# A change to a kernel

A Trainium2 kernel in raw Bass. Each change is traced through the code before it is run; then its result is given, and at the end why.

## The inputs

From the reference program:

~~~python
kernel_name = 'mk_seq_preln_d2_jaxref_r8_3889a9'
~~~

The reference program's inputs, by name, type and shape:

~~~text
L0_attn_x: float32 [4, 512, 256]
L0_attn_w_project: float32 [768, 256]
L0_attn_w_out: float32 [256, 256]
L0_ffn_router_w: float32 [2048, 256]
L0_ffn_router_b: float32 [2048]
L0_ffn_expert_w: float32 [8, 256, 256]
L0_ffn_expert_b: float32 [8, 256]
L1_attn_w_qkv: float32 [3072, 256]
L1_attn_w_proj: float32 [256, 2048]
L1_ffn_gate_W_packed: int32 [2048, 128]
L1_ffn_gate_scales: float32 [2048, 8]
L1_ffn_up_W_packed: int32 [2048, 128]
L1_ffn_up_scales: float32 [2048, 8]
L1_ffn_down_W_packed: int32 [256, 1024]
L1_ffn_down_scales: float32 [256, 64]
~~~

## The kernel

This version passes the check below. Parts that the changes do not touch are left out, as marked.

~~~python
from contextlib import ExitStack
from itertools import chain, islice
import numpy as np
import concourse.bass as bass
from concourse import mybir
F32 = mybir.dt.float32
F32R = mybir.dt.float32r
BF16 = mybir.dt.bfloat16
I32 = mybir.dt.int32
ALU = mybir.AluOpType
ACT = mybir.ActivationFunctionType
AX_X = mybir.AxisListType.X
P = 128
B = 4
S = 512
D = 256
KC = D // P
G = S // P
BANK = 512
EPS = 1e-5
class Store:
    def __init__(self, nc, stack):
        self.nc, self.stack = nc, stack
    def sb(self, name, shape, dt, side="left"):
        return self.stack.enter_context(self.nc.sbuf_tensor(name, shape, dt, side=side))
    def sem(self, name):
        return self.stack.enter_context(self.nc.semaphore(name))
def reach(eng, sem, value):
    if not (isinstance(value, int) and value <= 0):
        eng.wait_ge(sem, value)
def wait_alone(eng, sem, value, passed):
    eng.wait_ge(sem, value)
    eng.sem_inc(passed, 1)
# ... lines 34 to 46 left out
E = 8
EO = E * D
# ... lines 49 to 58 left out
class Dequant:
    def __init__(self, st, stage, passed_sp, tag):
        self.passed_sp = passed_sp
        words = stage[:, :, :].rearrange("p a n -> p (a n)").bitcast(I32)
# ... lines 63 to 67 left out
        self.load = [st.sem(f"load_unit{n}_{tag}") for n in (0, 1)]
        self.step = st.sem(f"dequant_{tag}")
    def fetch(self, sp, n, parity, w, s):
        if not isinstance(n, int) or n >= 2:
            wait_alone(sp, self.step, DQ * (n - 1), self.passed_sp)
        sp.dma_start(self.packed[parity], w).then_inc(self.load[parity], 16)
        for k in range(8):
            rows = self.scales[parity][16 * k:16 * (k + 1), :]
            sp.dma_start(rows, s[k:k + 1, :].to_broadcast([16, UC])).then_inc(self.load[parity], 16)
    def pieces(self, dve, n, parity, use, w_lo, w_hi):
        p, mag, code = self.packed[parity], self.mag[:, :, :], self.code
        s = self.scales[parity].rearrange("p (o n) -> p o n", o=1).to_broadcast([P, 2, UC])
        def made(k, ins):
            def piece():
                reach(dve, self.step, DQ * n + k)
                if k == 0:
                    dve.wait_ge(self.load[parity], 16 * 9 * (use + 1))
# ... lines 85 to 87 left out
        return [made(k, ins) for k, ins in enumerate([
# ... lines 89 to 96 left out
            lambda: dve.tensor_tensor(i32, i32, self.sign, ALU.bitwise_xor),
            lambda: dve.tensor_scalar(w_hi, mag, 0.5, None, ALU.mult),
            lambda: dve.scalar_tensor_tensor(w_lo, mag, 0.5, w_hi, ALU.mult, ALU.subtract),
        ])]
H0 = 16
HD0 = D // H0
HG = 4
# ... lines 104 to 110 stand in the diff
    return [
        [(a, 3, k) for k in range(4)],
        [(b, 3, k) for k in range(4)],
        [(a, 2, k) for k in range(3)] + [(a, 0, 0)],
        [(b, 2, k) for k in range(3)] + [(b, 0, 0)],
        [(a, 1, 0), (a, 1, 1), (b, 1, 0), (b, 1, 1)],
# ... lines 117 to 123 stand in the diff
        return work[:1] + [("turn", g)] + work[1:]
    m = max_work(2)
    prepared = m[:2] + PREPARE[:2] + m[2:3] + PREPARE[2:4] + m[3:4] + PREPARE[4:] + m[4:5]
    before = [] if first else [("proj", 0), ("proj", 1)]
    return [
        [("v", 0), ("v", 1), ("turn", 1)] + (m + before if last else prepared + before[:1] + m[5:8] + before[1:] + m[8:]),
        behind_turn(2, max_work(3)),
# ... lines 131 to 133 left out
def in_group(work, den, projects):
    cut = [0] + [round(len(work) * f) for f in (.1, .3, .4, .6, .7, .9, 1)]
    w = [[("work", x) for x in work[a:b]] for a, b in zip(cut, cut[1:])]
    norm = [("norm", q) for q in range(G)] if den else []
# ... lines 138 to 146 left out
def layer0_attention(nc, glob, A):
    X, ps, ident, identb = glob["X"], glob["ps"], glob["ident"], glob["identb"]
    passed_dve, passed_pool, passed_sp = glob["passed"]
    scratch_q, scratch_k = glob["scratch_q"], glob["scratch_k"]
    with ExitStack() as stack:
        st = Store(nc, stack)
        w_f = st.sb("w0_f", [P, KC, 3 * D], F32)
        w_hi = st.sb("w0_hi", [P, KC, 3 * D], BF16)
# ... lines 155 to 160 stand in the diff
        rstd = st.sb("rstd0", [P, G], F32)
        half = st.sb("half0", [P, G], F32)
        xn = st.sb("xn0", [P, G, D], F32)
        xT_hi = st.sb("xT0_hi", [P, KC, S], BF16)
        xT_lo = st.sb("xT0_lo", [P, KC, S], BF16)
        qk_hi = st.sb("qk_hi", [P, 4, S], BF16)
        qk_lo = st.sb("qk_lo", [P, 4, S], BF16)
        qs = st.sb("qs", [SHIFT + 2, H0, S], BF16)
        ks = st.sb("ks", [SHIFT + 2, H0, S], BF16)
        v = st.sb("v0", [P, G, H0, HB], F32)
        bm = st.sb("bm", [P, H0 // 2, 20], F32)
        mx = st.sb("mx", [P, H0, G], F32)
        mt_hi = st.sb("mt_hi", [HG * G, P], BF16)
        mt_lo = st.sb("mt_lo", [HG * G, P], BF16)
        pt = [st.sb(f"pt{k}", [P, HG, S - P * k], F32) for k in range(G)]
        o_raw = st.sb("o_raw", [P, S], F32)
        rec = st.sb("rec0", [P, S], F32)
        oT = st.sb("oT", [P, NG, S], F32)
        EQ = EO // B
        w_next = st.sb("w_next0", [P, 2, KC, EQ], F32)
        b_next = st.sb("b_next", [2, EQ], F32)
        b_part = st.sb("b_part", [2, 3, EQ], BF16)
        quarters = [(w[:, :, :].rearrange("p c (q n) -> p q c n", q=B)) for w in
                    (glob["rw_hi"], glob["rw_lo"], glob["ew_hi"], glob["ew_lo"])]
        b3_q = glob["stage"][:, :, :].rearrange("r m (q n) -> r q m n", q=B)
        load_next, load_b, s_next, s_b3 = st.sem("load_next0"), st.sem("load_b0"), st.sem("next0"), st.sem("b3")
        NEXT = 9
        STACKED = 16 * 8
        rows_set = st.sem("rows_set")
        x_first, x_rest = st.sem("x_first"), st.sem("x_rest")
        load, load_wo = st.sem("load0"), st.sem("load0_wo")
        const, const_v = st.sem("const0"), st.sem("const0v")
# ... lines 193 to 199 stand in the diff
        s_raw, s_den, s_rec, s_oT = st.sem("raw0"), st.sem("den0"), st.sem("rec0s"), st.sem("oT0")
        MAXB, STB, PVB, SELB = (0, 1), (2, 4), 6, 7
        BATCH_WORK = sum(map(len, bank_work(False, False)))
        def bank(n, width=BANK, off=0):
            return ps[:, n * BANK + off:n * BANK + off + width]
        ST_UNITS = [(0, (0, 1)), (0, (2, 3)), (1, (0, 1)), (1, (2, 3)), (2, (0, 1, 2, 3)), (3, (0, 1, 2, 3))]
# ... lines 206 to 209 left out
        def schedule(b, first, last):
            n = len(START) if first else len(START) - 2 + BATCH_WORK * b
            odd = len(START) % 2
            for g, work in enumerate(bank_work(first, last)):
                yield g, in_group(work, not (first and g == 0), g == 0 and not (first or last)), n, odd
                n, odd = n + len(work), (odd + len(work)) % 2
        LAST_WORK = len(START) - 2 + BATCH_WORK * (B - 1) + sum(map(len, bank_work(False, True)))
        assert BATCH_WORK % 2 == 0, "a batch's work starts in the same bank"
        def all_batches(eng, batch):
            batch(0, True, False)
# ... lines 220 to 225 stand in the diff
                for b in range(B):
                    sp.dma_start(X[:, b, :, :], A["x"][b].rearrange("(g p) d -> p g d", p=P)).then_inc(
                        x_rest if b else x_first, 16)
                    if b:
                        continue
                    sp.dma_start(w_f[:, :, :], A["w_project"].rearrange("(c p) n -> p c n", p=P)).then_inc(load, 16)
                sp.wait_ge(const_v, 1)
# ... lines 233 to 257 stand in the diff
                        sp.dma_start(
# ... lines 259 to 267 stand in the diff
                    for n, name in enumerate(("router_w", "expert_w")):
                        sp.dma_start(w_next[:, n, :, :], A[name].rearrange("(c p) (q n) -> q p c n", p=P, q=B)[b]
                                     ).then_inc(load_next, 16)
                    for n, name in enumerate(("router_b", "expert_b")):
                        sp.dma_start(b_next[n:n + 1, :], A[name].rearrange("o (q n) -> q o n", q=B)[b]
                                     ).then_inc(load_b, 16)
                    for g, order, n, odd in schedule(b, first, last):
                        work = [x for kind, x in order if kind == "work"]
                        if not (last and g == NG - 1):
                            g_next = (g + 1) % NG
# ... lines 278 to 284 stand in the diff
                        wait_alone(sp, rows_set, E + 1, passed_sp)
                    for part in range(3):
                        for m in range(2):
                            sp.dma_start(b3_q[part:part + 1, b, m, :], b_part[m:m + 1, part, :]).then_inc(s_b3, 16)
                all_batches(sp, batch)
# ... lines 290 to 302 stand in the diff
                                   in_=sel[:, :].rearrange("p (h r) -> p h r", r=HB),
                                   compare_op=ALU.not_equal, fill=1.0, base=-HD0,
                                   pattern=[[-HB, HG], [0, HB]], channel_multiplier=1).then_inc(const, 1)
                def split_next(b):
                    def after(n, ins):
                        def piece():
# ... lines 309 to 321 left out
                    return [
# ... lines 323 to 325 left out
                        after(1, lambda: pool.tensor_tensor(r_lo, w_next[:, 0, :, :], r_hi.bitcast(F32), ALU.subtract)),
                        after(2, lambda: pool.tensor_tensor(e_lo, w_next[:, 1, :, :], e_hi, ALU.subtract)),
                        after(3, lambda: pool.tensor_tensor(b_next[:, :], b_next[:, :], b_part[:, 0, :], ALU.subtract)),
                        after(6, lambda: pool.tensor_copy(b_part[:, 1, :], b_next[:, :])),
                        after(7, lambda: pool.tensor_tensor(b_next[:, :], b_next[:, :], b_part[:, 1, :], ALU.subtract)),
                        after(8, lambda: pool.tensor_copy(b_part[:, 2, :], b_next[:, :])),
                    ]
                def root(b):
                    wait_alone(pool, s_mv, G * b + G, passed_pool)
                    pool.tensor_scalar(rstd[:, :], mv[:, :, 1], EPS, None, ALU.add).then_inc(s_rstd, 1)
                    wait_alone(pool, s_rstd, 2 * b + 1, passed_pool)
# ... lines 337 to 347 stand in the diff
                        root(b + 1)
                    for g in range(NG):
                        for u, (kt, heads) in enumerate(ST_UNITS):
                            wait_alone(pool, s_exp, 6 * (NG * b + g) + u + 1, passed_pool)
                            t = pt[kt][:, heads[0]:heads[-1] + 1, 0:P]
                            pool.affine_select(out=t, in_=t, compare_op=ALU.is_ge, fill=0.0, base=0,
                                               pattern=[[0, len(heads)], [1, P]],
                                               channel_multiplier=-1).then_inc(s_msk, 1)
                            if g and u % 2:
                                more()
# ... lines 358 to 368 stand in the diff
                        for a, b_ in ((0, 0), (0, 1), (1, 0)):
                            mm = pe.matmul(out, lhs[a](c), rhs[b_](c), start=(n == 0), stop=(n == 3 * KC - 1))
                            n += 1
                    return mm
                def x_transposed(b, c, out):
                    pe.wait_ge(s_xn, G * b + G)
                    for g in range(G):
                        mm = pe.transpose(out(P, P * g), xn[:, g, P * c:P * (c + 1)], ident[:, :])
                    return mm
                def queries_keys(b, m, out):
                    pe.wait_ge(s_xhi, 2 * b + 2)
                    pe.wait_ge(s_xlo, 2 * b + 2)
                    return three(out(), [lambda c: w_hi[:, c, P * m:P * (m + 1)], lambda c: w_lo[:, c, P * m:P * (m + 1)]],
                                 [lambda c: xT_hi[:, c, :], lambda c: xT_lo[:, c, :]])
                def value_rows(half_, out):
                    for t in (2 * half_, 2 * half_ + 1):
                        mm = three(out(D, D * (t % 2)),
                                   [lambda c: xT_hi[:, c, P * t:P * (t + 1)], lambda c: xT_lo[:, c, P * t:P * (t + 1)]],
                                   [lambda c: w_hi[:, c, 2 * D:], lambda c: w_lo[:, c, 2 * D:]])
                    return mm
                def max_scores(b, g, i, o):
                    if i == 0:
                        pe.wait_ge(s_stk[g], STACKED * (b + 1))
                    blocks = max_units(2 * g + i // 5)[i % 5]
                    i = 0
                    while i < 4:
# ... lines 395 to 398 left out
                        pe.matmul(ps[:, o + P * i:o + P * (i + w)], qs[0:SHIFT, h, P * j:P * (j + 1)],
                                  ks[0:SHIFT, h, P * k0:P * (k0 + w)], start=(i == 0), stop=False, skip_group_check=True)
# ... lines 401 to 404 left out
                def projection(b, half_, out):
                    pe.wait_ge(s_oT, NG * b + NG)
                    for t in (2 * half_, 2 * half_ + 1):
                        for g in range(NG):
                            mm = pe.matmul(out(D, D * (t % 2)), oT[:, g, P * t:P * (t + 1)], wo[:, g, :],
                                           start=(g == 0), stop=(g == NG - 1))
                    return mm
                def turn_max(t, g, out):
                    pe.wait_ge(s_mx, t + 1)
                    return pe.transpose(out(P)[0:HG * G, :],
                                        mx[:, HG * g:HG * (g + 1), :].rearrange("p h j -> p (h j)"), ident[:, :])
                def work(b, n, parity, kind, arg, ahead, t_next=0):
                    reach(pe, s_taken, n - 1)
                    def out(width=BANK, off=0):
                        return bank(MAXB[parity], width, off)
                    mm = {
                        "xT": lambda: x_transposed(ahead, arg, out),
                        "qk": lambda: queries_keys(ahead, arg, out),
                        "v": lambda: value_rows(arg, out),
                        "max": lambda: max_scores(b if arg[0] >= 2 else ahead, arg[0], arg[1], MAXB[parity] * BANK),
                        "turn": lambda: turn_max(t_next, arg, out),
                        "proj": lambda: projection(b - 1, arg, out),
                    }[kind]()
                    mm.then_inc(s_work, 1)
                def score_unit(b, g, u):
                    kt, heads = ST_UNITS[u]
                    t = NG * b + g
                    if u == 0:
                        pe.wait_ge(s_shift, 32 * t + 32)
                    reach(pe, s_exp, 6 * t + u - 1)
                    for i, h in enumerate(heads):
                        c, w = st_col(u, i)
                        h += HG * g
                        mm = pe.matmul(ps[:, c:c + w], ks[:, h, P * kt:P * (kt + 1)], qs[:, h, P * kt:],
                                       start=True, stop=True, skip_group_check=True)
                    mm.then_inc(s_st, 1)
                def values(b, g, kt, values_taken):
                    t = NG * b + g
                    pe.wait_ge(s_msk, 6 * t + (2, 4, 5, 6)[kt])
                    if kt == 0:
                        reach(pe, s_raw, t)
                        if g == 0:
                            pe.wait_ge(s_taken, values_taken)
                    for h in range(HG):
                        mm = pe.matmul(ps[HB * h:HB * (h + 1), PVB * BANK + P * kt:(PVB + 1) * BANK],
                                       v[:, kt, HG * g + h, :], pt[kt][:, h, :],
                                       start=(kt == 0), stop=(kt == G - 1), skip_group_check=True)
                    mm.then_inc(s_pv, 1)
                def denominators(t):
                    pe.wait_ge(s_raw, t + 1)
# ... lines 455 to 463 stand in the diff
                        for kind, arg in order:
                            if kind == "score":
                                score_unit(b, g, arg)
                            elif kind == "den":
                                denominators(t - 1)
                            elif kind == "values":
                                values(b, g, arg, first_n + 2)
                            elif kind == "work":
                                work(b, n + i, (odd + i) % 2, *arg, b + 1, t + 1)
                                i += 1
                all_batches(pe, batch)
                denominators(NG * B - 1)
                for t in range(2):
                    work(B, LAST_WORK + t, (LAST_WORK + t) % 2, "proj", t, None)
            @block.scalar
# ... lines 479 to 496 stand in the diff
                    reach(act, s_pv, G * (t - 1) + kt + 1)
                    c, w = st_col(u, 0)
                    per = BANK // w
                    src = ps[:, c:c + len(heads) // per * BANK].rearrange(
                        "p (h q) -> p h q", h=len(heads))[:, :, 0:w]
                    act.activation(pt[kt][:, heads[0]:heads[-1] + 1, :], src, ACT.Exp).then_inc(s_exp, 1)
                def batch(b, first, last):
                    for g, order, n, odd in schedule(b, first, last):
                        i = 0
                        for kind, arg in order:
                            if kind == "score":
                                exponentials(b, g, arg)
                            elif kind == "work":
                                take(b + 1, n + i, (odd + i) % 2, *arg)
                                i += 1
                        t = NG * b + g
                        act.wait_ge(s_pv, G * t + G)
                        reach(act, s_oT, t)
# ... lines 515 to 517 left out
            def _(dve):
                def statistics(b):
                    dve.wait_ge(*((x_first, 16) if isinstance(b, int) and b == 0 else (x_rest, 16 * (B - 1))))
                    for g in range(G):
                        dve.bn_stats(stats[:, g, :], X[:, b, g, :]).then_inc(s_stat, 1)
                    for g in range(G):
                        wait_alone(dve, s_stat, G * b + g + 1, passed_dve)
                        dve.bn_aggr(mv[:, g, :], stats[:, g, :]).then_inc(s_mv, 1)
                dve.memset(wo[:, :, :], 0.0).then_inc(const_v, 1)
                dve.memset(v[:, :, :, :], 0.0).then_inc(const_v, 1)
# ... lines 528 to 536 stand in the diff
                        dve.tensor_scalar(xn[:, g, :], X[:, b, g, :], mv[:, g, 0:1], rstd[:, g:g + 1],
                                          ALU.subtract, ALU.mult).then_inc(s_xn, 1)
                def take(b, n, parity, kind, arg, ahead, t_next=0):
                    src = bank(MAXB[parity])
                    if kind == "xT":
                        dve.wait_ge(s_xhi, 2 * ahead + arg + 1)
# ... lines 543 to 549 stand in the diff
                        dve.wait_ge(s_work, n + 1)
                        ins = dve.tensor_copy(v[:, 2 * arg:2 * arg + 2, :, 0:HD0],
                                              src.rearrange("p (t h d) -> p t h d", t=2, d=HD0))
                    elif kind == "turn":
                        dve.wait_ge(s_work, n + 1)
                        reach(dve, s_shift, 32 * t_next)
                        dve.tensor_scalar(mt_hi[:, :], src[0:HG * G, 0:P], -1.0, None, ALU.mult).then_inc(s_mthi, 1)
                        dve.wait_ge(s_mthi, t_next + 1)
                        ins = dve.scalar_tensor_tensor(mt_lo[:, :], src[0:HG * G, 0:P], -1.0, mt_hi[:, :], ALU.mult,
                                                       ALU.subtract)
                    elif kind == "proj":
                        dve.wait_ge(s_work, n + 1)
                        xr = X[:, b - 1, 2 * arg:2 * arg + 2, :]
                        ins = dve.tensor_tensor(xr, src.rearrange("p (t n) -> p t n", t=2), xr, ALU.add)
                    else:
                        g, i = arg
# ... lines 566 to 568 left out
                    ins.then_inc(s_taken, 1)
                    if kind == "xT":
                        dve.wait_ge(s_taken, n + 1)
                        dve.sem_inc(s_xlo, 1)
                    if kind == "max" and arg[1] == 9:
                        row_max(arg[0], n)
                def row_max(g, n):
                    pr = slice(2 * g, 2 * g + 2)
                    dve.wait_ge(s_taken, n + 1)
                    m4 = mx[:, HG * g:HG * (g + 1), :].rearrange("p (r h) j -> p r h j", h=2)
# ... lines 579 to 581 left out
                    dve.tensor_reduce(m4[:, :, :, 1], bm[:, pr, 16:20].rearrange("p r (h k) -> p r h k", h=2), AX_X, ALU.max)
                    dve.tensor_copy(m4[:, :, :, 0], bm[:, pr, 8:16].rearrange("p r (h k) -> p r h k", h=2)[:, :, :, 3])\
                       .then_inc(s_mx, 1)
                def normalise(t, g, q):
                    dve.wait_ge(s_den, t + 1)
                    dve.reciprocal(rec[:, P * q:P * (q + 1)], bank(SELB, P, P * q)).then_inc(s_rec, 1)
                    if q == G - 1:
# ... lines 589 to 594 stand in the diff
                    if not last:
                        statistics(b + 1)
                    for g, order, n, odd in schedule(b, first, last):
                        i = 0
                        for kind, arg in order:
                            if kind == "norm":
                                normalise(NG * b + g - 1, (g - 1) % NG, arg)
                            elif kind == "work":
                                take(b, n + i, (odd + i) % 2, *arg, b + 1, NG * b + g + 1)
# ... lines 604 to 607 left out
                for q in range(G):
                    normalise(NG * B - 1, NG - 1, q)
# ... lines 610 to 613 left out
ZERO_STEP = 2.0 ** -100
# ... lines 615 to 621 left out
def layer0_mixture(nc, glob, A):
    X, ps, ident = glob["X"], glob["ps"], glob["ident"]
    passed_dve, passed_pool, _ = glob["passed"]
    with ExitStack() as stack:
        st = Store(nc, stack)
        rw_hi, rw_lo, ew_hi, ew_lo = (glob[n] for n in ("rw_hi", "rw_lo", "ew_hi", "ew_lo"))
        b3 = glob["stage"][0:4, :, :]
        q_next = st.sb("q_next", [P, KC, NW // B], F32)
        p_next = st.sb("p_next", [P, H1 // B, D], F32)
        wq_q = [w[:, :, :].rearrange("p c (q n) -> p q c n", q=B) for w in (glob["wq_hi"], glob["wq_lo"])]
        wp_q = [w[:, :, :].rearrange("p (q h) n -> p q h n", q=B) for w in (glob["wp_hi"], glob["wp_lo"])]
        ones4 = st.sb("ones4", [4, P], BF16)
        ties = st.sb("ties", [P, E, P], BF16)
        mag = st.sb("mag_logits", [P, E, D], BF16)
# ... lines 636 to 639 left out
        xn = st.sb("xn1", [P, 4, D], F32)
        xr_hi = st.sb("xr_hi", [P, KC, S], F32R)
        xr_lo = st.sb("xr_lo", [P, KC, S], F32R)
        xf = st.sb("xf", [P, KC, S], F32)
        xb_hi = [st.sb(f"xb_hi{n}", [P, KC, P], BF16) for n in range(2)]
        xb_lo = [st.sb(f"xb_lo{n}", [P, KC, P], BF16) for n in range(2)]
        lg = [st.sb(f"lg{n}", [P, E, D], F32) for n in range(2)]
        far, wt = st.sb("far", [P, E, D], F32), st.sb("wt", [P, E, D], F32)
        s4, h4 = st.sb("s4", [P, 4, D], F32), st.sb("h4", [P, 4, D], F32)
        h2, a2, c2 = (st.sb(n, [P, 2, D], F32) for n in ("h2", "a2", "c2"))
        m1, n1, c1, m2, both, mid = (st.sb(n, [P, D], F32) for n in ("m1", "n1", "c1", "m2", "both", "mid"))
        cw = [st.sb(f"cw{n}", [P, E], F32) for n in range(2)]
        load_next, s_next, const = st.sem("load_next1"), st.sem("next1"), st.sem("const1")
# ... lines 653 to 664 left out
        def over_experts(a, experts=E):
            return a[:, :].rearrange("p (o n) -> p o n", o=1).to_broadcast([P, experts, D])
        def all_batches(eng, batch):
            batch(0, True, False)
            with eng.Fori(1, B - 1) as b:
# ... lines 670 to 674 left out
        with nc.Block() as block:
            @block.sync
            def _(sp):
                def batch(b, first, last):
                    reach(sp, s_next, NEXT * b)
                    sp.dma_start(q_next[:, :, :], A["w_qkv"].rearrange("(c p) (q n) -> q p c n", p=P, q=B)[b]
                                 ).then_inc(load_next, 16)
                    sp.dma_start(p_next[:, :, :], A["w_proj"].rearrange("(q h p) n -> q p h n", p=P, q=B)[b]
                                 ).then_inc(load_next, 16)
                all_batches(sp, batch)
            @block.gpsimd
            def _(pool):
                pool.memset(half[:, :], -0.5).then_inc(const, 1)
                pool.memset(ones4[:, :], 1.0).then_inc(const, 1)
                for e in range(E):
                    pool.tensor_scalar(ties[:, e, :], glob["identb"][:, :], tie_break(e), None, ALU.mult).then_inc(const, 1)
                def split_next(b, k):
                    wait_alone(pool, s_next_hi, 2 * b + k + 1, passed_pool)
                    w, (hi, lo) = ((q_next, wq_q), (p_next, wp_q))[k]
                    pool.tensor_tensor(lo[:, b], w[:, :, :], hi[:, b], ALU.subtract).then_inc(s_next, 1)
                def tile_low(n, t):
                    wait_alone(pool, s_xbhi, n + 1, passed_pool)
                    pool.tensor_tensor(xb_lo[t % 2][:, :, :], xf[:, :, P * t:P * (t + 1)], xb_hi[t % 2][:, :, :],
                                       ALU.subtract).then_inc(s_xblo, 1)
                def from_middle(n, t):
                    wait_alone(pool, s_top, TOP * n + TOP, passed_pool)
                    if not isinstance(n, int) or n:
                        wait_alone(pool, s_cw, E * n, passed_pool)
                    pool.tensor_tensor(wt[:, :, :], lg[t % 2][:, :, :], over_experts(mid), ALU.subtract).then_inc(s_mid, 1)
# ... lines 704 to 717 left out
            def _(pe):
                pe.wait_ge(const, 2 + E)
                def products(out, x_hi, x_lo, w_hi, w_lo, cols, bias):
                    pe.matmul(out, ones4[:, :], bias, start=True, stop=False)
                    for c in range(KC):
                        pe.matmul(out, x_hi(c), w_hi[:, c, cols], start=False, stop=False)
                        pe.matmul(out, x_hi(c), w_lo[:, c, cols], start=False, stop=False)
                        mm = pe.matmul(out, x_lo(c), w_hi[:, c, cols], start=False, stop=(c == KC - 1))
                    return mm
                def x_transposed(b):
                    pe.wait_ge(s_xn, 4 * b + 4)
                    reach(pe, s_lg, NU * 4 * b)
                    for c in range(KC):
# ... lines 731 to 733 left out
                def router(b, n, t):
# ... lines 735 to 737 left out
                    tok = slice(P * t, P * (t + 1))
                    for u in range(NU):
                        reach(pe, s_lg, NU * (n - 1) + u + 1)
                        cols = slice(BANK * u, BANK * (u + 1))
                        products(bank(u), lambda c: xr_hi[:, c, tok], lambda c: xr_lo[:, c, tok], rw_hi, rw_lo, cols,
                                 b3[:, 0, cols]).then_inc(s_rt, 1)
                    for u in range(NU):
                        pe.wait_ge(s_abs, NU * n + u + 1)
                        for e in (2 * u, 2 * u + 1):
                            mm = pe.matmul(bank(u, D, D * (e % 2)), ties[:, e, :], mag[:, e, :], start=False, stop=True,
                                           skip_group_check=True)
                        mm.then_inc(s_pert, 1)
                def experts(n, t):
                    pe.wait_ge(s_xbhi, n + 1)
                    pe.wait_ge(s_xblo, n + 1)
                    for u in range(NU):
                        reach(pe, s_c, E * (n - 1) + 2 * (u + 1))
                        cols = slice(BANK * u, BANK * (u + 1))
# ... lines 756 to 768 left out
            def _(act):
                def x_parts(b):
                    reach(act, s_xblo, 4 * b)
                    for c in range(KC):
# ... lines 773 to 775 left out
                def tile_high(b, n, t):
                    act.wait_ge(s_xhi, 4 * b + 4)
                    reach(act, s_u, NU * (n - 1))
                    act.activation(xb_hi[t % 2][:, :, :], xf[:, :, P * t:P * (t + 1)], ACT.Copy).then_inc(s_xbhi, 1)
                def logits(n, t):
# ... lines 781 to 784 left out
                    for u in range(NU):
                        act.wait_ge(s_pert, NU * n + u + 1)
                        if u == 0:
                            reach(act, s_mid, n - 1)
                            reach(act, s_far, n - 1)
# ... lines 790 to 813 left out
            def _(dve):
                dve.wait_ge(const, 2)
# ... lines 816 to 821 left out
                def normalised(b):
                    dve.wait_ge(s_rstd, 2 * b + 2)
                    for j in range(4):
                        dve.tensor_scalar(xn[:, j, :], X[:, b, j, :], mv[:, j, 0:1], rstd[:, j:j + 1],
                                          ALU.subtract, ALU.mult).then_inc(s_xn, 1)
                def x_low(b):
                    for c in range(KC):
                        dve.wait_ge(s_xhi, 4 * b + 2 * c + 2)
                        dve.tensor_tensor(xr_lo[:, c, :], xf[:, c, :], xr_hi[:, c, :].bitcast(F32), ALU.subtract).then_inc(s_xlo, 1)
# ... lines 831 to 858 left out
                def from_second(n, t):
                    dve.tensor_tensor(far[:, :, :], lg[t % 2][:, :, :], over_experts(m2), ALU.subtract).then_inc(s_far, 1)
                def token_weights(n, t):
                    dve.wait_ge(s_far, n + 1)
                    dve.wait_ge(s_wt, n + 1)
                    for e in range(E):
                        dve.scalar_tensor_tensor(wt[:, e, :], far[:, e, :], 0.0, wt[:, e, :], ALU.is_ge, ALU.mult,
                                                 accum_out=cw[t % 2][:, e:e + 1]).then_inc(s_cw, 1)
                def weigh(b, n, t):
                    c_t = cw[t % 2]
                    dve.wait_ge(s_cw, E * n + E)
                    x = X[:, b, t, :]
                    for u in range(NU):
                        dve.wait_ge(s_u, NU * n + u + 1)
                        for e in (0, 1):
                            dve.scalar_tensor_tensor(x, bank(4 + u, D, D * e), c_t[:, 2 * u + e:2 * u + e + 1], x,
                                                     ALU.mult, ALU.add).then_inc(s_c, 1)
                            dve.wait_ge(s_c, E * n + 2 * u + e + 1)
# ... lines 877 to 901 left out
def layer1_attention(nc, glob, A):
    X, ps, ident = glob["X"], glob["ps"], glob["ident"]
    passed_dve, passed_pool, passed_sp = glob["passed"]
    with ExitStack() as stack:
        st = Store(nc, stack)
# ... lines 907 to 937 left out
        const, const_v = st.sem("const2"), st.sem("const2v")
        s_stat, s_mv, s_rstd = st.sem("stat2"), st.sem("mv2s"), st.sem("rstd2s")
        s_xn, s_tp, s_xhi, s_xlo = st.sem("xn2s"), st.sem("tp2"), st.sem("xhi2"), st.sem("xlo2")
        s_qk, s_qkhi, s_qklo = st.sem("qk1"), st.sem("qk1hi"), st.sem("qk1lo")
# ... lines 942 to 957 left out
        with nc.Block() as block:
# ... lines 959 to 968 left out
            def _(pool):
                pool.memset(half[:, :], -0.5).then_inc(const, 1)
                pool.memset(mask[:, :], -1.0e30).then_inc(const, 1)
                for m in range(P // 8):
                    pool.wait_ge(const, 2 + m)
                    mk = mask[:, :].rearrange("p (b q) -> p b q", q=8)
                    pool.affine_select(out=mk, in_=mk, compare_op=ALU.not_equal, fill=0.0, base=-8 * m,
                                       pattern=[[0, 4], [-1, 8]], channel_multiplier=1).then_inc(const, 1)
# ... lines 977 to 980 left out
            def _(pe):
                pe.wait_ge(const, 2 + P // 8)
# ... lines 983 to 996 left out
                def queries_keys(g, tiles):
                    pe.wait_ge(s_xhi, 2 * g + 2)
                    pe.wait_ge(s_xlo, 2 * g + 2)
                    for m in tiles:
# ... lines 1001 to 1005 left out
                        three(bank(m % 2),
                              [lambda c: wq_hi[:, c, w:w + P], lambda c: wq_lo[:, c, w:w + P]],
                              [lambda c: xT_hi[:, c, :], lambda c: xT_lo[:, c, :]], KC).then_inc(s_qk, 1)
                def values(g):
                    reach(pe, s_res, 2 * g)
                    for j in range(NB):
                        wv = [w[:, :, :].rearrange("p c (k n) -> p c k n", k=KV)[:, :, :, (HQ + 1) * HD1:]
                              for w in (wq_hi, wq_lo)]
                        three(bank(4 + j).rearrange("p (k n) -> p k n", k=KV),
                              [lambda c: xT_hi[:, c, P * j:P * (j + 1)], lambda c: xT_lo[:, c, P * j:P * (j + 1)]],
                              [lambda c: wv[0][:, c, :, :], lambda c: wv[1][:, c, :, :]], KC).then_inc(s_v, 1)
# ... lines 1017 to 1052 left out
                pe.wait_ge(const_v, 2)
# ... lines 1054 to 1065 left out
            def _(act):
# ... lines 1067 to 1072 left out
                def queries_keys_high(g, tiles):
                    for m in tiles:
                        act.wait_ge(s_qk, NM * g + m + 1)
                        act.activation(qk_hi[:, m // (HQ + 1), m % (HQ + 1), :], bank(m % 2),
                                       ACT.Copy).then_inc(s_qkhi, 1)
# ... lines 1078 to 1108 left out
            def _(dve):
                def softmax_a(g, j):
# ... lines 1111 to 1124 left out
                    dve.tensor_tensor(s[:, :, :], s[:, :, :],
                                      m[:, :].rearrange("p (h o) -> p h o", o=1).to_broadcast([P, H1, T8]),
                                      ALU.subtract).then_inc(s_sma, 1)
                    yield
                def softmax_b(g, j):
# ... lines 1130 to 1143 left out
                    for o in range(OC):
                        rows = slice(T8 * o, T8 * (o + 1))
                        dve.transpose(pT[j % 2][rows, :, o, :],
                                      s[rows, :, :].rearrange("p (k h) q -> p k (h q)", k=KV)).then_inc(s_smb, 1)
                        yield
                def outputs_lo(g, j):
                    n = NB * g + j
                    for k in range(KV):
                        dve.wait_ge(s_ohi, KV * n + k + 1)
                        dve.tensor_tensor(o_tile(oT_lo, j, k), bank(4 + k).rearrange("p (n q) -> p n q", q=T8),
                                          o_tile(oT_hi, j, k), ALU.subtract).then_inc(s_olo, 1)
                        yield
                def queries_keys_low(g):
                    for m in range(NM):
                        dve.wait_ge(s_qkhi, NM * g + m + 1)
                        k, h = m // (HQ + 1), m % (HQ + 1)
                        dve.tensor_tensor(qk_lo[:, k, h, :], bank(m % 2), qk_hi[:, k, h, :],
                                          ALU.subtract).then_inc(s_qklo, 1)
# ... lines 1162 to 1168 left out
                def normalised(g):
                    dve.wait_ge(s_rstd, 2 * g + 2)
                    for b in range(B):
                        dve.tensor_scalar(xn[:, b, :], X[:, b, g, :], mv[:, b, 0:1], rstd[:, b:b + 1],
                                          ALU.subtract, ALU.mult).then_inc(s_xn, 1)
                def x_low(g):
                    for c in range(KC):
                        dve.wait_ge(s_xhi, 2 * g + c + 1)
                        dve.tensor_tensor(xT_lo[:, c, :].rearrange("p (o b q) -> p b o q", b=B, q=8),
                                          bank(4 + c).rearrange("p (b o q) -> p b o q", b=B, q=8),
                                          xT_hi[:, c, :].rearrange("p (o b q) -> p b o q", b=B, q=8),
                                          ALU.subtract).then_inc(s_xlo, 1)
                statistics(0)
                for n in range(2):
                    dve.memset(pT[n][:, :, :, :], 0.0).then_inc(const_v, 1)
# ... lines 1184 to 1216 left out
def layer1_mlp(nc, glob, A):
    X, ps, ident = glob["X"], glob["ps"], glob["ident"]
    passed_dve, passed_pool, passed_sp = glob["passed"]
    with ExitStack() as stack:
        st = Store(nc, stack)
        w_hi = [glob[n] for n in ("gate_hi", "up_hi", "ew_hi")]
        w_lo = [glob[n] for n in ("gate_lo", "up_lo", "ew_lo")]
# ... lines 1224 to 1237 left out
        const = st.sem("const3")
# ... lines 1239 to 1251 left out
        with nc.Block() as block:
# ... lines 1253 to 1257 left out
            def _(pool):
                pool.memset(half[:, :], -0.5).then_inc(const, 1)
# ... lines 1260 to 1263 left out
            def _(pe):
                pe.wait_ge(const, 1)
# ... lines 1266 to 1347 left out
            def _(dve):
# ... lines 1349 to 1354 left out
                def normalised(b):
                    dve.wait_ge(s_rstd, 2 * b + 2)
                    for t in range(4):
                        dve.tensor_scalar(xn[:, t, :], X[:, b, t, :], mv[:, t, 0:1], rstd[:, t:t + 1],
                                          ALU.subtract, ALU.mult).then_inc(s_xn, 1)
                def x_low(b):
                    for c in range(2):
                        dve.wait_ge(s_xhi, 2 * b + c + 1)
                        dve.tensor_tensor(xT_lo[:, c, :], bank(2 * XPAIR + c), xT_hi[:, c, :], ALU.subtract).then_inc(s_xlo, 1)
# ... lines 1364 to 1374 left out
                def low(n, m):
                    dve.wait_ge(s_ihi, n + 1)
                    reach(dve, s_dn, n - 1)
                    dve.tensor_tensor(it_lo[m % 2][:, :], it[m % 2][:, :], it_hi[m % 2][:, :], ALU.subtract).then_inc(s_ilo, 1)
# ... lines 1379 to 1411 left out
def build(nc, A, out, phases=(1, 2, 3, 4)):
    with ExitStack() as stack:
        st = Store(nc, stack)
# ... lines 1415 to 1421 left out
        glob = {
            "passed": [st.sem(f"passed_{n}") for n in ("dve", "pool", "sp")],
            "rw_hi": layer0.sb("rw_hi", [P, KC, EO], F32R, "right"), "rw_lo": layer0.sb("rw_lo", [P, KC, EO], F32R, "right"),
            "ew_hi": st.sb("ew_hi", [P, KC, EO], BF16), "ew_lo": st.sb("ew_lo", [P, KC, EO], BF16),
            "stage": st.sb("stage", [P, 2, EO], BF16),
            "X": X, "ps": ps, "ident": ident, "identb": identb,
            "scratch_q": nc.dram_tensor("scratch_q", [2, D, S], BF16, kind="Internal").ap(),
            "scratch_k": nc.dram_tensor("scratch_k", [2, D, S], BF16, kind="Internal").ap(),
# ... lines 1430 to 1454 left out
        with nc.Block() as block:
            @block.sync
            def _(sp):
                for b in range(B):
                    sp.dma_start(out[b].rearrange("(g p) d -> p g d", p=P), X[:, b, :, :]).then_inc(stored, 16)
                sp.wait_ge(stored, 16 * B)
def layouts(L0_attn_x, L0_attn_w_project, L0_attn_w_out, L0_ffn_router_w, L0_ffn_router_b, L0_ffn_expert_w,
            L0_ffn_expert_b, L1_attn_w_qkv, L1_attn_w_proj, L1_ffn_gate_W_packed, L1_ffn_gate_scales,
            L1_ffn_up_W_packed, L1_ffn_up_scales, L1_ffn_down_W_packed, L1_ffn_down_scales):
    E, O = L0_ffn_expert_b.shape
# ... lines 1465 to 1495 left out
~~~

## The check

Each version is built for the chip and then run in the instruction-level simulator with its race detector on. The run must end, and the outputs must be finite and agree with the reference within bounds. A version can fail by a data race, a semaphore race, a deadlock, NaN or inf, wrong values, a read of memory that it has not written, or a refusal by the build. The simulator fills memory that was never written with NaN and refuses most reads of bytes that still belong to an earlier tile.

## Change 1, to the kernel above

~~~diff
--- before.py
+++ after.py
@@ -104,7 +104,7 @@
 NG = H0 // HG
 HB = 32
 STK = 4 * HD0
-SHIFT = 96
+SHIFT = STK
 NEG = -3.0e38
 def max_units(pair):
     a, b = 2 * pair, 2 * pair + 1
@@ -117,7 +117,7 @@
     ]
 def max_work(g):
     return [("max", (g, n)) for n in range(10)]
-PREPARE = [("xT", 0), ("xT", 1), ("qk", 0), ("qk", 1), ("qk", 2), ("qk", 3)]
+PREPARE = [("xT", 0), ("xT", 1), ("qk", 0), ("qk", 2), ("qk", 1), ("qk", 3)]
 START = PREPARE + max_work(0) + max_work(1)[:2] + [("turn", 0)] + max_work(1)[2:]
 def bank_work(first, last):
     def behind_turn(g, work):
@@ -155,6 +155,7 @@
         w_lo = st.sb("w0_lo", [P, KC, 3 * D], BF16)
         wo = st.sb("wo0", [P, NG, D], F32)
         maskneg = st.sb("maskneg", [P, P], BF16)
+        ones_row = st.sb("ones_row", [H0 * G, P], BF16)
         sel = st.sb("sel0", [P, P], F32)
         stats = st.sb("stats0", [P, G, 6], F32)
         mv = st.sb("mv0", [P, G, 2], F32)
@@ -193,7 +194,8 @@
         wsplit_hi, wsplit_lo = st.sem("wsplit0_hi"), st.sem("wsplit0_lo")
         s_stat, s_mv, s_rstd = st.sem("stat0"), st.sem("mv0s"), st.sem("rstd0s")
         s_xn, s_xhi, s_xlo, s_qkhi = st.sem("xn0s"), st.sem("xhi0"), st.sem("xlo0"), st.sem("qkhi")
-        s_scr, s_stk = st.sem("scr"), [st.sem(f"stack{g}") for g in range(NG)]
+        s_scr, s_stk = [st.sem(f"scr{n}") for n in (0, 1)], [st.sem(f"stack{g}") for g in range(NG)]
+        s_ones = st.sem("ones_rows")
         s_work, s_taken, s_mx = st.sem("bank_work"), st.sem("bank_taken"), st.sem("row_max")
         s_mthi, s_shift = st.sem("mthi"), st.sem("shift")
         s_st, s_exp, s_msk, s_pv = st.sem("scoreT"), st.sem("expd"), st.sem("masked"), st.sem("pv0")
@@ -220,6 +222,14 @@
             with eng.Fori(1, B - 1) as b:
                 batch(b, False, False)
             batch(B - 1, False, True)
+        def stack_rows(eng, g, which):
+            heads = slice(HG * g, HG * (g + 1))
+            for n in which:
+                scr, dst, hi_lo_rows = ((scratch_q, qs, ((0, 2), (1, 3))), (scratch_k, ks, ((0, 1), (2, 3))))[n]
+                for part, rows in enumerate(hi_lo_rows):
+                    for r in rows:
+                        eng.dma_start(dst[HD0 * r:HD0 * (r + 1), heads, :],
+                                      scr[part].rearrange("(h d) t -> d h t", d=HD0)[:, heads, :]).then_inc(s_stk[g], 16)
         with nc.Block() as block:
             @block.sync
             def _(sp):
@@ -233,25 +243,19 @@
                 for h in range(HG):
                     sp.dma_start(wo[HB * h:HB * h + HD0, :, :],
                                  A["w_out"].rearrange("(g i d) n -> i d g n", i=HG, d=HD0)[h]).then_inc(load_wo, 16)
-                def copy_parts(b, qk_work):
-                    for g in range(NG):
+                def copy_parts(b, qk_work, half_):
+                    for g in (2 * half_, 2 * half_ + 1):
                         if not (isinstance(b, int) and b == 0):
                             wait_alone(sp, s_stk[g], STACKED * b, passed_sp)
                     for n, scr in enumerate((scratch_q, scratch_k)):
+                        m = 2 * n + half_
+                        sp.wait_ge(s_taken, qk_work[m] + 1)
                         for part, buf in enumerate((qk_hi, qk_lo)):
-                            sp.wait_ge(s_taken, qk_work[2 * n + 1] + 1)
-                            sp.dma_start(scr[part].rearrange("(m p) t -> p m t", p=P),
-                                         buf[:, 2 * n:2 * n + 2, :]).then_inc(s_scr, 16)
-                    wait_alone(sp, s_scr, 64 * b + 64, passed_sp)
+                            sp.dma_start(scr[part, P * half_:P * (half_ + 1), :], buf[:, m, :]).then_inc(s_scr[half_], 16)
                 def stack_group(b, g):
+                    wait_alone(sp, s_scr[g // 2], 64 * b + 64, passed_sp)
                     reach(sp, s_st, 6 * (NG * (b - 1) + g + 1))
-                    heads = slice(HG * g, HG * (g + 1))
-                    for scr, dst, hi_lo_rows in ((scratch_q, qs, ((0, 2), (1, 3))), (scratch_k, ks, ((0, 1), (2, 3)))):
-                        for part, rows in enumerate(hi_lo_rows):
-                            for r in rows:
-                                sp.dma_start(dst[HD0 * r:HD0 * (r + 1), heads, :],
-                                             scr[part].rearrange("(h d) t -> d h t", d=HD0)[:, heads, :]
-                                             ).then_inc(s_stk[g], 16)
+                    stack_rows(sp, g, (0, 1))
                 def shift_group(t, g, turned):
                     for part, (buf, done, count) in enumerate(((mt_hi, s_mthi, t + 1), (mt_lo, s_taken, turned + 1))):
                         sp.wait_ge(done, count)
@@ -259,9 +263,15 @@
                             qs[SHIFT + part:SHIFT + part + 1, HG * g:HG * (g + 1), :].rearrange(
                                 "o h (j q) -> o (h j) q", q=P),
                             buf[:, :]).then_inc(s_shift, 16)
-                copy_parts(0, [START.index(("qk", m)) for m in range(4)])
-                for g in range(NG):
-                    stack_group(0, g)
+                sp.wait_ge(const, 1)
+                for r in (SHIFT, SHIFT + 1):
+                    sp.dma_start(ks[r:r + 1, :, :].rearrange("o h (j q) -> o (h j) q", q=P), ones_row[:, :]
+                                 ).then_inc(s_ones, 16)
+                for half_ in range(2):
+                    copy_parts(0, [START.index(("qk", m)) for m in range(4)], half_)
+                    wait_alone(sp, s_scr[half_], 64, passed_sp)
+                    for g in (2 * half_, 2 * half_ + 1):
+                        stack_rows(sp, g, (0,))
                 shift_group(0, 0, START.index(("turn", 0)))
                 def batch(b, first, last):
                     reach(sp, s_next, NEXT * b)
@@ -278,7 +288,8 @@
                             shift_group(NG * b + g + 1, g_next, n + work.index(("turn", g_next)))
                         if not last:
                             if g == 0:
-                                copy_parts(b + 1, [n + work.index(("qk", m)) for m in range(4)])
+                                for half_ in range(2):
+                                    copy_parts(b + 1, [n + work.index(("qk", m)) for m in range(4)], half_)
                             stack_group(b + 1, g)
                     wait_alone(sp, s_next, NEXT * b + NEXT, passed_sp)
                     if first:
@@ -290,13 +301,11 @@
                 sp.wait_ge(s_b3, 96 * B)
             @block.gpsimd
             def _(pool):
-                for e in range(E):
-                    pool.memset(glob["stage"][0:4, 0, D * e:D * (e + 1)], -e * ZERO_STEP).then_inc(rows_set, 1)
-                pool.memset(glob["stage"][0:4, 1, :], 0.0).then_inc(rows_set, 1)
+                pool.memset(ones_row[:, :], 1.0).then_inc(const, 1)
                 pool.memset(half[:, :], -0.5).then_inc(const, 1)
                 pool.memset(maskneg[:, :], 0.0).then_inc(const, 1)
                 pool.memset(sel[:, :], 0.0).then_inc(const, 1)
-                pool.wait_ge(const, 3)
+                pool.wait_ge(const, 4)
                 pool.affine_select(out=maskneg[:, :], in_=maskneg[:, :], compare_op=ALU.is_ge, fill=NEG, base=0,
                                    pattern=[[-1, P]], channel_multiplier=1).then_inc(const, 1)
                 pool.affine_select(out=sel[:, :].rearrange("p (h r) -> p h r", r=HB),
@@ -337,11 +346,9 @@
                     pool.tensor_tensor(rstd[:, :], rstd[:, :], half[:, :], ALU.pow).then_inc(s_rstd, 1)
                 root(0)
                 pool.wait_ge(s_rstd, 2)
-                pool.memset(ks[SHIFT:SHIFT + 2, :, :], 1.0).then_inc(const, 1)
-                pool.wait_ge(const, 6)
-                pool.memset(ks[STK:SHIFT, :, :], 0.0).then_inc(const, 1)
-                pool.wait_ge(const, 7)
-                pool.memset(qs[STK:SHIFT, :, :], 0.0).then_inc(const, 1)
+                for e in range(E):
+                    pool.memset(glob["stage"][0:4, 0, D * e:D * (e + 1)], -e * ZERO_STEP).then_inc(rows_set, 1)
+                pool.memset(glob["stage"][0:4, 1, :], 0.0).then_inc(rows_set, 1)
                 def batch(b, first, last):
                     more = work_between(split_next(b))
                     if not last:
@@ -358,11 +365,7 @@
                 all_batches(pool, batch)
             @block.tensor
             def _(pe):
-                pe.wait_ge(wsplit_hi, 1)
-                pe.wait_ge(wsplit_lo, 1)
-                pe.wait_ge(const, 5)
-                pe.wait_ge(const_v, 3)
-                pe.wait_ge(load_wo, 16 * HG)
+                pe.wait_ge(const, 6)
                 def three(out, lhs, rhs):
                     n = 0
                     for c in range(KC):
@@ -455,9 +458,13 @@
                     reach(pe, s_rec, G * t)
                     pe.matmul(bank(SELB), sel[:, :], o_raw[:, :], start=True, stop=True).then_inc(s_den, 1)
                 for n, (kind, arg) in enumerate(START):
-                    if n == len(PREPARE):
-                        pe.wait_ge(const, 8)
+                    if n == KC:
+                        pe.wait_ge(wsplit_hi, 1)
+                        pe.wait_ge(wsplit_lo, 1)
                     work(0, n, n % 2, kind, arg, 0)
+                pe.wait_ge(s_ones, 32)
+                pe.wait_ge(const_v, 3)
+                pe.wait_ge(load_wo, 16 * HG)
                 def batch(b, first, last):
                     for g, order, n, odd in schedule(b, first, last):
                         t, i, first_n = NG * b + g, 0, n
@@ -479,18 +486,21 @@
             def _(act):
                 act.wait_ge(load, 16)
                 act.activation(w_hi[:, :, :], w_f[:, :, :], ACT.Copy).then_inc(wsplit_hi, 1)
-                act.wait_ge(const_v, 3)
                 def take(b, n, parity, kind, arg):
                     if kind == "xT":
                         act.wait_ge(s_work, n + 1)
                         act.activation(xT_hi[:, arg, :], bank(MAXB[parity]), ACT.Copy).then_inc(s_xhi, 1)
                     if kind == "qk":
                         act.wait_ge(s_work, n + 1)
-                        reach(act, s_scr, 64 * b)
+                        reach(act, s_scr[arg % 2], 64 * b)
                         act.activation(qk_hi[:, arg, :], bank(MAXB[parity]), ACT.Copy,
                                        scale=(HD0 ** -0.5 if arg < 2 else 1.0)).then_inc(s_qkhi, 1)
                 for n, (kind, arg) in enumerate(START):
                     take(0, n, n % 2, kind, arg)
+                for half_ in range(2):
+                    act.wait_ge(s_scr[half_], 64)
+                    for g in (2 * half_, 2 * half_ + 1):
+                        stack_rows(act, g, (1,))
                 def exponentials(b, g, u):
                     t, (kt, heads) = NG * b + g, ST_UNITS[u]
                     act.wait_ge(s_st, 6 * t + u + 1)
@@ -528,9 +538,6 @@
                 dve.wait_ge(const_v, 2)
                 dve.memset(v[:, :, :, HD0:HD0 + 1], 1.0).then_inc(const_v, 1)
                 statistics(0)
-                dve.wait_ge(load, 16)
-                dve.wait_ge(wsplit_hi, 1)
-                dve.tensor_tensor(w_lo[:, :, :], w_f[:, :, :], w_hi[:, :, :], ALU.subtract).then_inc(wsplit_lo, 1)
                 def normalised(b):
                     dve.wait_ge(s_rstd, 2 * b + 2)
                     for g in range(G):
@@ -543,7 +550,7 @@
                         ins = dve.tensor_tensor(xT_lo[:, arg, :], src, xT_hi[:, arg, :], ALU.subtract)
                     elif kind == "qk":
                         dve.wait_ge(s_qkhi, 4 * ahead + arg + 1)
-                        reach(dve, s_scr, 64 * ahead)
+                        reach(dve, s_scr[arg % 2], 64 * ahead)
                         ins = dve.scalar_tensor_tensor(qk_lo[:, arg, :], src, (HD0 ** -0.5 if arg < 2 else 1.0),
                                                        qk_hi[:, arg, :], ALU.mult, ALU.subtract)
                     elif kind == "v":
@@ -589,6 +596,9 @@
                         dve.wait_ge(s_rec, G * (t + 1))
                         dve.tensor_tensor(oT[:, g, :], o_raw[:, :], rec[:, :], ALU.mult).then_inc(s_oT, 1)
                 normalised(0)
+                dve.wait_ge(load, 16)
+                dve.wait_ge(wsplit_hi, 1)
+                dve.tensor_tensor(w_lo[:, :, :], w_f[:, :, :], w_hi[:, :, :], ALU.subtract).then_inc(wsplit_lo, 1)
                 for n, (kind, arg) in enumerate(START):
                     take(0, n, n % 2, kind, arg, 0)
                 def batch(b, first, last):
~~~

### Trace

1. The diff, hunk by hunk.
- `SHIFT` goes from 96 to `STK` = 4 * 16 = 64, so `qs` and `ks` shrink from 98 to 66 partitions.
- `PREPARE` changes order to qk 0, 2, 1, 3; this feeds `START` and `prepared`.
- New SBUF buffer `ones_row` [64, 128] BF16, 256 bytes per partition.
- `s_scr` becomes two semaphores, one per half; new semaphore `s_ones`.
- New `stack_rows` helper, called from SP and from ACT.
- `copy_parts` and `stack_group` work by half. SP loads ones into `ks` rows 64 and 65.
- Pool: the `stage` memsets move after `root(0)`, `ones_row` is memset first, and the `ks`/`qs` memsets go.
- PE: the waits on `wsplit`, `const_v` and `load_wo` move later; const 5 and 8 become 6.
- ACT: loses its `const_v` wait, uses `s_scr[arg % 2]`, and issues the batch 0 k stacks.
- DVE: `w_lo` moves after `normalised(0)`; `s_scr` is indexed by half.

2. Does the smaller `SHIFT` leave a row unwritten or misread? `max_scores` reads `qs[0:SHIFT]` and `ks[0:SHIFT]`, now 64 rows. `stack_rows` writes 16 rows for each r in 0..3, which is rows 0..63. `score_unit` reads all 66 rows. Rows 64 and 65 of `ks` come from the two ones DMAs (64 x 128 elements per row, matching 16 heads * 512). Rows 64 and 65 of `qs` come from `shift_group`. PE executes `pe.wait_ge(s_ones, 32)` before the first batch, and `START` runs only max work on rows 0..63. Every row has a writer and a wait.

3. Constant counts. Pool increments `const` for ones_row 1, half 2, maskneg 3, sel 4, then waits for 4; the two affine_selects give 5 and 6. PE's wait for 6 covers maskneg and sel. SP's wait for 1 is met by the first Pool instruction, which is `ones_row`; the Trainium skill describes GpSimdE's queue as strict FIFO, and completion requires all eight cores. `rows_set` still totals 8 + 1 = 9 = E + 1, and SP waits for that before its stage writes.

4. Removed PE and ACT waits. In `START`, items 0 and 1 are transposes needing `s_xn` and `ident`, whose writer is in left-out lines. At n == 2 PE waits for both `wsplit` semaphores before the first qk product. DVE makes `w_lo` after `normalised(0)` and before its first take, and PE needs DVE's takes only from item 2 on (`reach(pe, s_taken, 1)`), so there is no cycle. `v` and `wo` are first read in the batches, after `const_v` 3 and `load_wo`.

5. Scratch halves. For each half, q and k times hi and lo give 4 DMAs, 64 counts per batch; the waits are 64 * b + 64. Column m = 2n + half_ goes to rows 128 * half_ onward, which hold heads 8 * half_ to 8 * half_ + 7, groups 2 * half_ and 2 * half_ + 1; `s_scr[g // 2]` matches. In batch 0 SP issues 4 q DMAs per group and ACT 4 k DMAs, so 8 * 16 = 128 = `STACKED`. Before scratch is rewritten, SP waits for `s_stk[g]` at 128 * b for both groups of the half. ACT's takes in `START` end at item 5, so its stacks do not wait on max work. Ordering holds here.

6. Does the new qk order agree with counters indexed by `arg`? ACT increments `s_qkhi` once per qk in processing order 0, 2, 1, 3. DVE still uses `dve.wait_ge(s_qkhi, 4 * ahead + arg + 1)`. In `START`, items are xT0 = 0, xT1 = 1, qk0 = 2, qk2 = 3, qk1 = 4, qk3 = 5. DVE at item 2 waits for 1. DVE at item 3 (arg 2) waits for 3, although its own high part is the second increment; the third comes from qk1, item 4. PE's item 4 needs `reach(pe, s_taken, n - 1)` = 3, that is items 0..2 taken. That is met, so PE runs item 4 in the other bank, ACT converts it, and the count reaches 3. Item 4 on DVE waits for 2, already past; item 5 waits for 4. `START` finishes with an over-strict wait but no stop.

7. The same in batch 0. `START` has 6 + 10 + 2 + 1 + 8 = 27 items, so n starts at 27. The work for g = 0 is v0 27, v1 28, turn1 29, then `prepared`: `m[:2] + PREPARE[:2] + m[2:3] + PREPARE[2:4] + m[3:4] + PREPARE[4:] + m[4:5]`. That places m0 at 30, m1 31, xT0 32, xT1 33, m2 34, qk0 35, qk2 36, m3 37, qk1 38, qk3 39. A max item now stands between qk2 and qk1.

8. The counters at item 36. `ahead` is 1. After `START`, `s_qkhi` is 4; qk0 makes it 5 and qk2 makes it 6. DVE takes item 35 (wait 5), leaving `s_taken` = 36, then at item 36 (arg 2) waits for 4 + 2 + 1 = 7. The seventh increment is ACT's take of qk1, item 38, which first does `act.wait_ge(s_work, 39)`. PE's item 37 needs `s_taken` 36 and can run. PE's item 38 needs `s_taken` 37, which requires item 36 taken. DVE waits on ACT, ACT on PE, and PE on DVE.

9. Can anything else supply the missing count? The printed increments of `s_qkhi` come only from ACT's qk branch; `s_taken` is incremented only by DVE's `ins.then_inc(s_taken, 1)`, in program order. Interleaved score, norm and value entries change neither counter. With the old order, arg 2 was the third qk, so the count it waited for was its own; under the new order it asks for one qk too many. SP's `copy_parts(1, ...)` also stops, needing `s_taken` 37 for qk2. The cycle does not depend on timing.

10. Other places. The DVE and ACT reuse waits `s_scr[arg % 2], 64 * ahead` map m = 0, 2 to half 0 and m = 1, 3 to half 1, which agrees with `m = 2 * n + half_`. `qk_work` is looked up by m through `index`, so SP follows the new order. DMA issue from ACT is an allowed HWDGE use. The added space is 256 bytes per partition, which is small.

11. Weighing. The forecast is a stop in batch 0, group 0, with DVE at item 36 waiting for `s_qkhi` 7, ACT for `s_work` 39 and PE for `s_taken` 37. It should occur on every schedule, and no earlier race or unwritten read was found in `START`.

Verdict before the run: it deadlocks (chance of passing: 3 in 100).

### Result

The version deadlocked.

~~~text
DeadlockException: Deadlock detected!
simulate(): machine quiescent with 5 timeline(s) still parked — deadlock:
  Core 0: DVE waits for ACT, ACT waits for PE, PE waits for DVE.
  The program has branches, so an instruction said to be still to come may never run.
  Core 0: DVE is stuck at I-3122 (EventSemaphore, just before kernel.py:554): qkhi (Sem123) is 6 and must be >= 7. ACT I-2582 (Activation, kernel.py:496) would add 1, but comes 1 instruction after I-2581, where ACT is stuck; 5 more instructions would add to it.
  Core 0: ACT is stuck at I-2581 (EventSemaphore, just before kernel.py:496): bank_work (Sem131) is 38 and must be >= 39. PE I-1131 (Matmult, kernel.py:373) would add 1, but comes 6 instructions after I-1125, where PE is stuck; 123 more instructions would add to it.
  Core 0: PE is stuck at I-1125 (EventSemaphore, just before kernel.py:373): bank_taken (Sem132) is 36 and must be >= 37. DVE I-3123 (TensorScalarPtr, kernel.py:554) would add 1, but comes 1 instruction after I-3122, where DVE is stuck; 125 more instructions would add to it.
  Core 0: SP is stuck at I-139 (DMACopy, kernel.py:254): bank_taken (Sem132) is 36 and must be >= 37. DVE I-3123 (TensorScalarPtr, kernel.py:554) would add 1, but comes 1 instruction after I-3122, where DVE is stuck; 125 more instructions would add to it.
  Core 0: PL is stuck at I-482 (EventSemaphore, just before kernel.py:360): expd (Sem137) is 5 and must be >= 6. ACT I-2587 (Activation, kernel.py:512) would add 1, but comes 4 instructions after I-2581, where ACT is stuck; 66 more instructions would add to it.
~~~

## Trying a fix

Step 8 found this fault: the message shows DVE at `qkhi` 6 of 7, ACT at `bank_work` 38 of 39 and PE at `bank_taken` 36 of 37. The repair must count by position in `PREPARE`: qk2 waits one too long, qk1 one too short.

~~~diff
--- before.py
+++ after.py
@@ -550,5 +550,5 @@
                         ins = dve.tensor_tensor(xT_lo[:, arg, :], src, xT_hi[:, arg, :], ALU.subtract)
                     elif kind == "qk":
-                        dve.wait_ge(s_qkhi, 4 * ahead + arg + 1)
+                        dve.wait_ge(s_qkhi, 4 * ahead + PREPARE.index((kind, arg)) - KC + 1)
                         reach(dve, s_scr[arg % 2], 64 * ahead)
                         ins = dve.scalar_tensor_tensor(qk_lo[:, arg, :], src, (HD0 ** -0.5 if arg < 2 else 1.0),
~~~

`PREPARE.index` gives 2, 4, 3, 5 for qk 0 to 3; less `KC`, plus one, each waits for its own increment: 1, 3, 2, 4. At item 36 DVE then needs 6, already reached, and the cycle opens. qk1 now also waits for its own `qk_hi`. No buffer or semaphore is added. The remaining risk is a race the stop hid, in the split scratch halves, the two queues stacking batch 0 or left-out lines; the printed counts for these agree. Chance of passing: 87 in 100.

The patched version passed the check.

The pass confirms that the stop is gone and that no race or wrong value shows behind it in the simulator; the patched version was not run on a chip. The patch cures the fault: only a wait target changes, the new qk order stays, and no overlap is given up. The printed lines show no other wait to mend: `qk_work[m]` is already a position. The short wait of qk1 was harmless before the patch too, since qk2's longer wait, for a count that includes qk1's own increment, came first on DVE.

## Why change 1 failed

Where the increments of a counting semaphore come in a fixed order, a wait has to reach the position of the increment that it needs, and must not ask for one that can come only after the wait has passed; this follows from the code. Before the change `PREPARE` listed qk 0, 1, 2, 3, so label and position were equal and `arg` served as both. A chip would hang too (not run): the Trainium skill's "Debugging Trainium Hangs" names an unsatisfiable set of semaphore waits as a cause.

The trace in hindsight. The forecast was right, and step 8 decided it; its values are those of the message. Recounting the 27 items of `START`, items 35 to 39 and the waits changed none of them. Step 6 correctly found that `START` does not stop, because there qk1 directly follows qk2 and PE needs only `s_taken` 3; the reported `bank_taken` of 36 confirms it. Step 4 left the writer of `ident` to left-out lines, and step 2's reading of `max_scores` passes over left-out lines. The pass of the patched version settles for the simulator that the halved scratch semaphores and the moved waits, which it keeps, hold.

To carry over. When a change reorders work that shares one counting semaphore, check every wait whose target is computed from an item's label instead of its position. A target that is too low can let a read pass early, unless an earlier wait covers it; one that is too high stops the kernel where the extra increment depends on the waiter or never comes, and is only over-strict elsewhere.
